# A change to a kernel

A Trainium2 kernel in raw Bass. Each change is traced through the code before it is run; then its result is given, and at the end why.

## The inputs

From the reference program:

~~~python
kernel_name = 'mk_rec_standalone_d1_rec_r8_6b59be'
_drawn_inputs = setup_inputs
def setup_inputs(seed: int=0):
    np.random.seed(seed)
    _w = jnp.asarray
    def _rec_inputs():
        import jax
        import jax.numpy as jnp
        _rk = jax.random.key(seed)
        r_user = jax.random.randint(jax.random.fold_in(_rk, 1), (2048,), 72, 499949, jnp.int32)
        r_item = jax.random.randint(jax.random.fold_in(_rk, 2), (2048,), 13, 99986, jnp.int32)
        return (r_user, r_item)
    r_user, r_item = _rec_inputs()
    def _L0_rec_setup():
        import jax, jax.numpy as jnp
        import numpy as np
        B = 2048
        USER_NUM = 62500
        ITEM_NUM = 12500
        D = 512
        DEEP = [512, 256, 128, 64]
        key = jax.random.key(seed)
        ks = jax.random.split(key, 12)
        s = 0.02
        inp = {'user': jax.random.randint(ks[0], (B,), 0, USER_NUM, dtype=jnp.int64 if jax.config.jax_enable_x64 else jnp.int32), 'item': jax.random.randint(ks[1], (B,), 0, ITEM_NUM, dtype=jnp.int64 if jax.config.jax_enable_x64 else jnp.int32), 'user_emb': jax.random.normal(ks[2], (USER_NUM, D // 2), dtype=jnp.float32) * s, 'item_emb': jax.random.normal(ks[3], (ITEM_NUM, D // 2), dtype=jnp.float32) * s, 'cw1': jax.random.normal(ks[4], (D,), dtype=jnp.float32) * s, 'cw2': jax.random.normal(ks[5], (D,), dtype=jnp.float32) * s, 'dW1': jax.random.normal(ks[6], (DEEP[0], DEEP[1]), dtype=jnp.float32) * s, 'db1': jnp.zeros((DEEP[1],), dtype=jnp.float32), 'dW2': jax.random.normal(ks[7], (DEEP[1], DEEP[2]), dtype=jnp.float32) * s, 'db2': jnp.zeros((DEEP[2],), dtype=jnp.float32), 'dW3': jax.random.normal(ks[8], (DEEP[2], DEEP[3]), dtype=jnp.float32) * s, 'db3': jnp.zeros((DEEP[3],), dtype=jnp.float32), 'Wo': jax.random.normal(ks[9], (D + DEEP[3], 1), dtype=jnp.float32) * s, 'bo': jnp.zeros((1,), dtype=jnp.float32)}
        return inp
    _L0_rec_all = _L0_rec_setup()
    _L0_rec_in = {k: v for k, v in _L0_rec_all.items() if k in ('user_emb', 'item_emb', 'cw1', 'cw2', 'dW1', 'db1', 'dW2', 'db2', 'dW3', 'db3', 'Wo', 'bo')}
    del _L0_rec_all
    return {'r_user': r_user, 'r_item': r_item, 'L0_rec_user_emb': _L0_rec_in['user_emb'], 'L0_rec_item_emb': _L0_rec_in['item_emb'], 'L0_rec_cw1': _L0_rec_in['cw1'], 'L0_rec_cw2': _L0_rec_in['cw2'], 'L0_rec_dW1': _L0_rec_in['dW1'], 'L0_rec_db1': _L0_rec_in['db1'], 'L0_rec_dW2': _L0_rec_in['dW2'], 'L0_rec_db2': _L0_rec_in['db2'], 'L0_rec_dW3': _L0_rec_in['dW3'], 'L0_rec_db3': _L0_rec_in['db3'], 'L0_rec_Wo': _L0_rec_in['Wo'], 'L0_rec_bo': _L0_rec_in['bo']}
def setup_inputs(seed=0):
    import zlib
    import numpy as np
    out = dict(_drawn_inputs(seed))
    spreads = {'L0_rec_db1': (0.0, 0.1), 'L0_rec_db2': (0.0, 0.1), 'L0_rec_db3': (0.0, 0.1)}
    factors = {'L0_rec_cw1': 27.056, 'L0_rec_cw2': 5.045, 'L0_rec_dW1': 8.0, 'L0_rec_dW2': 8.0}
    for name, (base, spread) in spreads.items():
        noise = np.random.default_rng([zlib.crc32(name.encode()), seed]).standard_normal(out[name].shape)
        drawn = base * np.exp(spread * noise) if base else spread * noise
        out[name] = jnp.asarray(drawn.astype(out[name].dtype))
    for name, factor in factors.items():
        out[name] = (out[name] * factor).astype(out[name].dtype)
    return out
~~~

## The kernel

This version passes the check below. Lines that stand in the diff are not repeated here, as marked.

~~~python
from contextlib import ExitStack
import concourse.bass as bass
from concourse import mybir
P = 128
def recommender(nc, user_ids, item_ids, user_emb, item_emb, cw1, cw2,
                dW1, db1, dW2, db2, dW3, db3, Wo, bo, scores):
    f32, f32r, i32 = mybir.dt.float32, mybir.dt.float32r, mybir.dt.int32
    ALU, ACT = mybir.AluOpType, mybir.ActivationFunctionType
    BATCH = user_ids.shape[0]
    HALF = user_emb.shape[1]
# ... lines 11 to 42 stand in the diff
        w2 = sb("w2", [P, C2, H2])
        w2_hi = sb("w2_hi", [P, C2, H2], f32r)
        w2_lo = sb("w2_lo", [P, C2, H2], f32r)
        w3 = sb("w3", [P, H3])
        R_DOT, R_B1, R_B2, R_B3, R_WOH = 0, DOTS * C1, DOTS * C1 + C2, DOTS * C1 + C2 + 1, DOTS * C1 + C2 + 2
        ROWS = R_WOH + 1
        vec_rows = sb("vec_rows", [P, P])
        vec = sb("vec", [P, ROWS])
        neg_b1 = sb("neg_b1", [P, C2])
# ... lines 52 to 101 stand in the diff
            sp.dma_start(vec_rows[R_B2:R_B3, :], row(db2)).then_inc(vec_landed, 16)
            sp.dma_start(vec_rows[R_DOT:R_DOT + C1, :], row(cw1)).then_inc(vec_landed, 16)
            sp.dma_start(vec_rows[R_DOT + C1:R_DOT + 2 * C1, :], row(cw2)).then_inc(vec_landed, 16)
# ... lines 105 to 112 stand in the diff
            sp.dma_start(scores.rearrange("(p t) -> p t", t=TILES), score[:, :]).then_inc(stored, 16)
            sp.wait_ge(stored, 16)
        @block.gpsimd
        def _(pool):
            pool.memset(ident[:, :], 0.0).then_inc(ident_zeroed, 1)
# ... lines 118 to 272 stand in the diff
            def vectors_to_columns():
                pe.wait_ge(vec_landed, 16 * 7)
                nc.tensor.transpose(h2p[:, 0:P], vec_rows[:, :], ident[:, :]).then_inc(vecT_done, 1)
            def fold_b1():
# ... lines 277 to 398 stand in the diff
def kernel(**inputs):
    import numpy as np
    import concourse.bacc as bacc
    from concourse.bass_utils import run_bass_kernel_spmd
    nc = bacc.Bacc("TRN2", target_bir_lowering=False, num_devices=1)
    arrays = {name: np.ascontiguousarray(inputs[name]) for name in INPUTS}
    args = [nc.dram_tensor(name, a.shape, mybir.dt.from_np(a.dtype), kind="ExternalInput").ap()
            for name, a in arrays.items()]
    batch = arrays["r_user"].shape[0]
    scores = nc.dram_tensor("scores", (batch,), mybir.dt.float32, kind="ExternalOutput").ap()
    recommender(nc, *args, scores)
    ran = run_bass_kernel_spmd(nc, [arrays], core_ids=[0])
    return ran.results[0]["scores"]
~~~

## The check

Each version is built for the chip and then run in the instruction-level simulator with its race detector on. The run must end, and the outputs must be finite and agree with the reference within bounds. A version can fail by a data race, a semaphore race, a deadlock, NaN or inf, wrong values, a read of memory that it has not written, or a refusal by the build. The simulator fills memory that was never written with NaN and refuses most reads of bytes that still belong to an earlier tile.

## Change 1, to the kernel above

~~~diff
--- before.py
+++ after.py
@@ -11,32 +11,39 @@
     D = 2 * HALF
     H1, H2, H3 = dW1.shape[1], dW2.shape[1], dW3.shape[1]
     TILES = BATCH // P
-    S = 2
-    N = S * P
-    BLOCKS = TILES // S
     CH = HALF // P
     C1 = D // P
     C2 = H1 // P
-    UNITS = 2 * BLOCKS
     TABLES = (user_emb, item_emb)
     DOTS = 3
+    Q = 32
+    BANK = 512
     WARM_UP = 14
-    Q = 32
+    SIZE = [2] + [4] * ((TILES - 4) // 4) + [2]
+    BLOCKS = len(SIZE)
+    FIRST = [sum(SIZE[:b]) for b in range(BLOCKS)]
+    LAST = BLOCKS - 1
+    def rows_of(b):
+        return SIZE[b] * P
+    def pieces(b, table):
+        per_table = SIZE[b] // 2
+        before = sum(SIZE[:b]) + table * per_table
+        return list(range(before, before + per_table))
     with ExitStack() as ctx:
         def sb(name, shape, dt=f32):
             return ctx.enter_context(nc.sbuf_tensor(name, shape, dt))
         def psum(name):
-            return ctx.enter_context(nc.psum_tensor(name, [P, 512], f32))
+            return ctx.enter_context(nc.psum_tensor(name, [P, BANK], f32))
         def sem(name):
             return ctx.enter_context(nc.semaphore(name))
         ids = sb("ids", [P, 2, TILES], i32)
         wrap = sb("wrap", [P, 2, TILES])
         wrapped = sb("wrapped", [P, 2, TILES])
         row_ids = sb("row_ids", [P, 2, TILES], i32)
-        x = sb("x", [P, UNITS, S, HALF])
-        xT = sb("xT", [P, UNITS, CH, N])
-        xT_hi = sb("xT_hi", [P, UNITS, CH, N], f32r)
-        xT_lo = sb("xT_lo", [P, UNITS, CH, N], f32r)
+        x = sb("x", [P, 2, TILES, HALF])
+        xT = sb("xT", [P, TILES * C1 * P])
+        xT_hi = sb("xT_hi", [P, TILES * C1 * P], f32r)
+        xT_lo = sb("xT_lo", [P, TILES * C1 * P], f32r)
         w1 = sb("w1", [P, C1, H1])
         w1_hi = sb("w1_hi", [P, C1, H1], f32r)
         w1_lo = sb("w1_lo", [P, C1, H1], f32r)
@@ -52,50 +59,56 @@
         b2_folded = sb("b2_folded", [P, 1])
         bo_all = sb("bo_all", [P, 1])
         dot_w = sb("dot_w", [P, C1, Q])
-        woh = sb("woh", [P, Q])
+        woh = sb("woh", [P, 2, 4])
+        pairs = sb("pairs", [P, 2, 4])
+        pick = sb("pick", [P, 4])
         ident = sb("ident", [P, P])
-        h1_hi = sb("h1_hi", [P, 2, C2, N], f32r)
-        h1_lo = sb("h1_lo", [P, 2, C2, N], f32r)
-        h2 = sb("h2", [P, 2, N])
-        h3 = sb("h3", [P, 2, N])
-        dots = sb("dots", [P, 2, P])
-        parts = sb("parts", [P, BLOCKS, S, 2, 4])
-        both = sb("both", [P, TILES, 4])
+        h1_hi = sb("h1_hi", [P, 2, C2, BANK], f32r)
+        h1_lo = sb("h1_lo", [P, 2, C2, BANK], f32r)
+        h2 = sb("h2", [P, 2, BANK])
+        h3 = sb("h3", [P, 2, BANK // 2])
+        dots = sb("dots", [P, 2, BANK])
+        rows = sb("rows", [P, TILES, 4])
         cross2 = sb("cross2", [P, TILES])
         cross = sb("cross", [P, TILES])
         score = sb("score", [P, TILES])
         tp = [psum("tp0"), psum("tp1")]
-        h1p = [[psum(f"h1p{buf}{n}") for n in range(C2)] for buf in range(2)]
-        h23_bank, dot_bank = psum("h23_bank"), psum("dot_bank")
-        h2p, h3p = h23_bank[:, 0:N], h23_bank[:, N:N + P]
-        last_part = h23_bank[:, N + P:N + P + S]
-        dotp, dotTp = dot_bank[:, 0:P], dot_bank[:, P:2 * P]
-        def dot_regions(b):
-            return (tp[0][:, 0:P], tp[0][:, P:2 * P]) if b == BLOCKS - 1 else (dotp, dotTp)
+        h1p = [psum("h1p0"), psum("h1p1"), psum("h1p2")]
+        h2p, dotp, mixed = psum("h2p"), psum("dotp"), psum("mixed")
+        h3p = mixed[:, 0:BANK // 2]
+        rowsp = [mixed[:, 256:272], mixed[:, 272:288]]
+        last_part = mixed[:, 288:290]
+        foldp = mixed[:, 290:291]
+        def of_piece(tile, k):
+            return tile[:, k * BANK:(k + 1) * BANK]
+        def chunk(tile, b, c):
+            start = FIRST[b] * C1 * P + c * rows_of(b)
+            return tile[:, start:start + rows_of(b)]
         ids_landed = [sem("user_ids_landed"), sem("item_ids_landed")]
-        vec_landed, w1_landed = sem("vec_landed"), sem("w1_landed")
+        vec_landed = sem("vec_landed")
+        w1_landed = [sem("w1_user_landed"), sem("w1_item_landed")]
         w2_landed, w3_landed, bo_landed = sem("w2_landed"), sem("w3_landed"), sem("bo_landed")
-        x_landed = [sem(f"x_landed{k}") for k in range(UNITS)]
+        x_landed = [[sem(f"x{table}_{t}_landed") for t in range(TILES)] for table in range(2)]
         wrap_done, ids_ready = sem("wrap_done"), sem("ids_ready")
-        vec_zeroed = sem("vec_zeroed")
-        zeroed, ident_zeroed, ident_ready = sem("zeroed"), sem("ident_zeroed"), sem("ident_ready")
+        vec_zeroed, zeroed = sem("vec_zeroed"), sem("zeroed")
+        ident_zeroed, ident_ready = sem("ident_zeroed"), sem("ident_ready")
+        pairs_ready, pick_ready = sem("pairs_ready"), sem("pick_ready")
         vecT_done, vec_ready, cols_ready = sem("vecT_done"), sem("vec_ready"), sem("cols_ready")
         fold_done, b2_ready = sem("fold_done"), sem("b2_ready")
         w1_hi_ready, w1_lo_ready = sem("w1_hi_ready"), sem("w1_lo_ready")
         w2_hi_ready, w2_lo_ready = sem("w2_hi_ready"), sem("w2_lo_ready")
         xT_done, hi_ready, whole_ready, lo_ready = sem("xT_done"), sem("hi_ready"), sem("whole_ready"), sem("lo_ready")
         h1_done, h1_hi_ready, h1_lo_ready = sem("h1_done"), sem("h1_hi_ready"), sem("h1_lo_ready")
-        h2_done, h2_ready, h3_done = sem("h2_done"), sem("h2_ready"), sem("h3_done")
-        h3a_ready, h3b_ready = sem("h3a_ready"), sem("h3b_ready")
-        dots_done, dots_ready, dotsT_done, parts_ready = sem("dots_done"), sem("dots_ready"), sem("dotsT_done"), sem("parts_ready")
-        both_ready, cross2_ready, cross_ready, score_ready = sem("both_ready"), sem("cross2_ready"), sem("cross_ready"), sem("score_ready")
-        last_dots_done, last_part_done, stored = sem("last_dots_done"), sem("last_part_done"), sem("stored")
+        h2_done, h2_ready, h3_done, h3_ready = sem("h2_done"), sem("h2_ready"), sem("h3_done"), sem("h3_ready")
+        dots_done, dots_ready = sem("dots_done"), sem("dots_ready")
+        rows_done, rows_kept = sem("rows_done"), sem("rows_kept")
+        cross2_ready, cross_ready, score_ready = sem("cross2_ready"), sem("cross_ready"), sem("score_ready")
+        last_part_done, stored = sem("last_part_done"), sem("stored")
         block = ctx.enter_context(nc.Block())
         @block.sync
         def _(sp):
             sp.dma_start(ids[:, 0, :], user_ids.rearrange("(p t) -> p t", t=TILES)).then_inc(ids_landed[0], 16)
-            sp.dma_start(ids[:, 1, :], item_ids.rearrange("(p t) -> p t", t=TILES)).then_inc(ids_landed[1], 16)
-            sp.dma_start(w1[:, :, :], dW1.rearrange("(c p) n -> p c n", p=P)).then_inc(w1_landed, 16)
+            sp.dma_start(w1[:, 0:CH, :], dW1[0:HALF, :].rearrange("(c p) n -> p c n", p=P)).then_inc(w1_landed[0], 16)
             row = lambda v: v.rearrange("(r n) -> r n", n=P)
             sp.wait_ge(vec_zeroed, 1)
             sp.dma_start(vec_rows[R_B1:R_B2, :], row(db1)).then_inc(vec_landed, 16)
@@ -105,8 +118,8 @@
             sp.dma_start(vec_rows[R_DOT + 2 * C1:R_B1, :], Wo[0:D, :].rearrange("(r n) o -> r (n o)", n=P)).then_inc(vec_landed, 16)
             sp.dma_start(vec_rows[R_B3:R_WOH, :].rearrange("a (r n) -> a r n", n=H3),
                          db3.rearrange("(a r n) -> a r n", a=1, r=1).to_broadcast([1, P // H3, H3])).then_inc(vec_landed, 16)
-            sp.dma_start(vec_rows[R_WOH:ROWS, 0:H3], Wo[D:D + H3, :].rearrange("(r n) o -> r (n o)", n=H3)).then_inc(vec_landed, 16)
-            sp.dma_start(w2[:, :, :], dW2.rearrange("(c p) n -> p c n", p=P)).then_inc(w2_landed, 16)
+            sp.dma_start(vec_rows[R_WOH:ROWS, :].rearrange("a (r n) -> a r n", n=H3),
+                         Wo[D:D + H3, :].rearrange("(a r n) o -> a r (n o)", a=1, r=1).to_broadcast([1, P // H3, H3])).then_inc(vec_landed, 16)
             sp.dma_start(w3[:, :], dW3).then_inc(w3_landed, 16)
             sp.dma_start(bo_all[:, :], bo.rearrange("(a n) -> a n", a=1).to_broadcast([P, 1])).then_inc(bo_landed, 16)
             sp.wait_ge(score_ready, 2)
@@ -118,155 +131,154 @@
             pool.wait_ge(ident_zeroed, 1)
             pool.affine_select(out=ident[:, :], in_=ident[:, :], compare_op=ALU.not_equal, fill=1.0,
                                base=0, pattern=[[-1, P]], channel_multiplier=1).then_inc(ident_ready, 1)
-            for k in range(UNITS):
-                if k < 2:
-                    pool.wait_ge(ids_ready, k + 1)
-                for s in range(S):
-                    t = (k // 2) * S + s
-                    pool.indirect_dma_start(
-                        out=x[:, k, s, :], out_offset=None, in_=TABLES[k % 2],
-                        in_offset=bass.IndirectOffsetOnAxis(ap=row_ids[:, k % 2, t:t + 1], axis=0),
-                    ).then_inc(x_landed[k], 16)
+            for b in range(BLOCKS):
+                for table in range(2):
+                    if b == 0:
+                        pool.wait_ge(ids_ready, table + 1)
+                    for t in range(FIRST[b], FIRST[b] + SIZE[b]):
+                        pool.indirect_dma_start(
+                            out=x[:, table, t, :], out_offset=None, in_=TABLES[table],
+                            in_offset=bass.IndirectOffsetOnAxis(ap=row_ids[:, table, t:t + 1], axis=0),
+                        ).then_inc(x_landed[table][t], 16)
         @block.scalar
         def _(act):
+            act.dma_start(ids[:, 1, :], item_ids.rearrange("(p t) -> p t", t=TILES)).then_inc(ids_landed[1], 16)
+            act.dma_start(w1[:, CH:C1, :], dW1[HALF:D, :].rearrange("(c p) n -> p c n", p=P)).then_inc(w1_landed[1], 16)
+            act.dma_start(w2[:, :, :], dW2.rearrange("(c p) n -> p c n", p=P)).then_inc(w2_landed, 16)
             act.preload_act_table(ACT.Relu)
-            act.wait_ge(w1_landed, 16)
-            nc.scalar.activation(w1_hi[:, :, :], w1[:, :, :], ACT.Copy).then_inc(w1_hi_ready, 1)
-            def hi_of(k):
-                act.wait_ge(xT_done, k + 1)
-                nc.scalar.activation(xT_hi[:, k, :, :], tp[k % 2][:, :], ACT.Copy).then_inc(hi_ready, 1)
-            def whole_of(k):
-                act.wait_ge(lo_ready, k + 1)
-                nc.scalar.activation(xT[:, k, :, :], tp[k % 2][:, :], ACT.Copy).then_inc(whole_ready, 1)
+            def hi_of(b, table):
+                for k in pieces(b, table):
+                    act.wait_ge(xT_done, k + 1)
+                    nc.scalar.activation(of_piece(xT_hi, k), tp[k % 2][:, :], ACT.Copy).then_inc(hi_ready, 1)
+            def whole_of(b, table):
+                for k in pieces(b, table):
+                    nc.scalar.activation(of_piece(xT, k), tp[k % 2][:, :], ACT.Copy).then_inc(whole_ready, 1)
+            def keep_dots(b):
+                act.wait_ge(dots_done, b + 1)
+                if b >= 2:
+                    act.wait_ge(rows_done, b - 1)
+                nc.scalar.activation(dots[:, b % 2, 0:rows_of(b)], dotp[:, 0:rows_of(b)], ACT.Copy).then_inc(dots_ready, 1)
             def keep_h2(b):
                 act.wait_ge(h2_done, b + 1)
                 if b == 0:
                     act.wait_ge(b2_ready, 1)
                 if b >= 2:
                     act.wait_ge(h3_done, b - 1)
-                nc.scalar.activation(h2[:, b % 2, :], h2p[:, 0:N], ACT.Relu, bias=b2_folded[:, 0:1]).then_inc(h2_ready, 1)
-            def keep_h3_first(b):
+                nc.scalar.activation(h2[:, b % 2, 0:rows_of(b)], h2p[:, 0:rows_of(b)], ACT.Relu,
+                                     bias=b2_folded[:, 0:1]).then_inc(h2_ready, 1)
+            def keep_h3(b):
                 act.wait_ge(h3_done, b + 1)
-                if b == 0:
-                    act.wait_ge(zeroed, 4)
-                if b >= 2:
-                    act.wait_ge(dots_done, b - 1)
-                nc.scalar.activation(h3[0:H3, b % 2, 0:P], h3p[0:H3, 0:P], ACT.Relu,
-                                     bias=vec[0:H3, R_B3:R_B3 + 1]).then_inc(h3a_ready, 1)
-            def keep_dots(b):
-                if b == BLOCKS - 1:
-                    act.wait_ge(last_dots_done, 1)
-                else:
-                    act.wait_ge(dots_done, b + 1)
-                if b >= 2:
-                    act.wait_ge(dotsT_done, b - 1)
-                nc.scalar.activation(dots[:, b % 2, :], dot_regions(b)[0], ACT.Copy).then_inc(dots_ready, 1)
-            hi_of(0)
+                if b >= 2:
+                    act.wait_ge(rows_done, b - 1)
+                nc.scalar.activation(h3[:, b % 2, 0:rows_of(b) // 2], h3p[:, 0:rows_of(b) // 2], ACT.Relu,
+                                     bias=vec[:, R_B3:R_B3 + 1]).then_inc(h3_ready, 1)
+            for table in range(2):
+                act.wait_ge(w1_landed[table], 16)
+                nc.scalar.activation(w1_hi[:, table * CH:(table + 1) * CH, :], w1[:, table * CH:(table + 1) * CH, :],
+                                     ACT.Copy).then_inc(w1_hi_ready, 1)
             act.wait_ge(w2_landed, 16)
             nc.scalar.activation(w2_hi[:, :, :], w2[:, :, :], ACT.Copy).then_inc(w2_hi_ready, 1)
-            whole_of(0)
+            act.wait_ge(vec_ready, 1)
+            hi_of(0, 0)
+            whole_of(0, 0)
             for b in range(BLOCKS):
-                if b >= 2:
-                    keep_dots(b - 2)
-                hi_of(2 * b + 1)
+                hi_of(b, 1)
+                whole_of(b, 1)
                 if b >= 1:
+                    keep_dots(b - 1)
                     keep_h2(b - 1)
-                whole_of(2 * b + 1)
-                if b + 1 < BLOCKS:
-                    hi_of(2 * b + 2)
+                if b < LAST:
+                    hi_of(b + 1, 0)
+                    whole_of(b + 1, 0)
                 if b >= 1:
-                    keep_h3_first(b - 1)
-                if b + 1 < BLOCKS:
-                    whole_of(2 * b + 2)
-            keep_dots(BLOCKS - 2)
-            keep_dots(BLOCKS - 1)
-            keep_h2(BLOCKS - 1)
-            keep_h3_first(BLOCKS - 1)
+                    keep_h3(b - 1)
+            keep_dots(LAST)
+            keep_h2(LAST)
+            keep_h3(LAST)
         @block.vector
         def _(dve):
             nc.vector.memset(vec_rows[:, :], 0.0).then_inc(vec_zeroed, 1)
             nc.vector.memset(dot_w[:, :, :], 0.0).then_inc(zeroed, 1)
-            nc.vector.memset(woh[:, :], 0.0).then_inc(zeroed, 1)
-            for buf in range(2):
-                nc.vector.memset(h3[H3:P, buf, :], 0.0).then_inc(zeroed, 1)
+            nc.vector.memset(woh[:, :, :], 0.0).then_inc(zeroed, 1)
             for table in range(2):
-                rows = TABLES[table].shape[0]
+                count = TABLES[table].shape[0]
                 dve.wait_ge(ids_landed[table], 16)
-                nc.vector.tensor_scalar(wrap[:, table, :], ids[:, table, :], 0.0, float(rows),
+                nc.vector.tensor_scalar(wrap[:, table, :], ids[:, table, :], 0.0, float(count),
                                         ALU.is_lt, ALU.mult).then_inc(wrap_done, 1)
                 dve.wait_ge(wrap_done, 2 * table + 1)
                 nc.vector.tensor_tensor(wrapped[:, table, :], wrap[:, table, :], ids[:, table, :], ALU.add).then_inc(wrap_done, 1)
                 dve.wait_ge(wrap_done, 2 * table + 2)
-                nc.vector.tensor_scalar(row_ids[:, table, :], wrapped[:, table, :], 0.0, float(rows - 1),
+                nc.vector.tensor_scalar(row_ids[:, table, :], wrapped[:, table, :], 0.0, float(count - 1),
                                         ALU.max, ALU.min).then_inc(ids_ready, 1)
+            dve.wait_ge(ident_ready, 1)
+            blocks_of_ident = ident[:, :].rearrange("p (c q) -> p c q", q=Q)
+            nc.vector.tensor_tensor(pairs[:, :, :], blocks_of_ident[:, 0:2, 0:4], blocks_of_ident[:, 2:4, 0:4], ALU.add).then_inc(pairs_ready, 1)
+            dve.wait_ge(pairs_ready, 1)
+            nc.vector.tensor_tensor(pick[:, :], pairs[:, 0, :], pairs[:, 1, :], ALU.add).then_inc(pick_ready, 1)
             def lo_of(k):
                 dve.wait_ge(hi_ready, k + 1)
-                nc.vector.tensor_tensor(xT_lo[:, k, :, :], tp[k % 2][:, :].rearrange("p (c n) -> p c n", c=CH),
-                                        xT_hi[:, k, :, :].bitcast(f32), ALU.subtract).then_inc(lo_ready, 1)
-            dve.wait_ge(w1_hi_ready, 1)
-            nc.vector.tensor_tensor(w1_lo[:, :, :], w1[:, :, :], w1_hi[:, :, :].bitcast(f32), ALU.subtract).then_inc(w1_lo_ready, 1)
+                nc.vector.tensor_tensor(of_piece(xT_lo, k), tp[k % 2][:, :], of_piece(xT_hi, k).bitcast(f32),
+                                        ALU.subtract).then_inc(lo_ready, 1)
+            def lo_of_table(b, table):
+                for k in pieces(b, table):
+                    lo_of(k)
+            for table in range(2):
+                dve.wait_ge(w1_hi_ready, table + 1)
+                nc.vector.tensor_tensor(w1_lo[:, table * CH:(table + 1) * CH, :], w1[:, table * CH:(table + 1) * CH, :],
+                                        w1_hi[:, table * CH:(table + 1) * CH, :].bitcast(f32), ALU.subtract).then_inc(w1_lo_ready, 1)
+            dve.wait_ge(w2_hi_ready, 1)
+            nc.vector.tensor_tensor(w2_lo[:, :, :], w2[:, :, :], w2_hi[:, :, :].bitcast(f32), ALU.subtract).then_inc(w2_lo_ready, 1)
             dve.wait_ge(vecT_done, 1)
             nc.vector.tensor_copy(vec[:, :], h2p[:, 0:ROWS]).then_inc(vec_ready, 1)
             dve.wait_ge(vec_ready, 1)
-            dve.wait_ge(zeroed, 4)
+            dve.wait_ge(zeroed, 2)
+            nc.vector.tensor_scalar(neg_b1[:, :], vec[:, R_B1:R_B2], -1.0, None, ALU.mult).then_inc(cols_ready, 1)
             nc.vector.tensor_copy(dot_w[:, :, 0:DOTS],
                                   vec[:, R_DOT:R_B1].rearrange("p (i c) -> p c i", c=C1)).then_inc(cols_ready, 1)
-            nc.vector.tensor_copy(woh[:, DOTS:DOTS + 1], vec[:, R_WOH:ROWS]).then_inc(cols_ready, 1)
-            nc.vector.tensor_scalar(neg_b1[:, :], vec[:, R_B1:R_B2], -1.0, None, ALU.mult).then_inc(cols_ready, 1)
-            dve.wait_ge(cols_ready, 3)
-            lo_of(0)
-            dve.wait_ge(w2_hi_ready, 1)
-            nc.vector.tensor_tensor(w2_lo[:, :, :], w2[:, :, :], w2_hi[:, :, :].bitcast(f32), ALU.subtract).then_inc(w2_lo_ready, 1)
-            def keep_h1(b):
-                for n in range(C2):
-                    dve.wait_ge(h1_done, C2 * b + n + 1)
-                    if b >= 2:
-                        dve.wait_ge(h2_done, b - 1)
-                    nc.vector.tensor_scalar(h1_hi[:, b % 2, n, :], h1p[b % 2][n][:, 0:N], neg_b1[:, n:n + 1], None,
-                                            ALU.max).then_inc(h1_hi_ready, 1)
-                    dve.wait_ge(h1_hi_ready, C2 * b + n + 1)
-                    nc.vector.scalar_tensor_tensor(h1_lo[:, b % 2, n, :], h1p[b % 2][n][:, 0:N], neg_b1[:, n:n + 1],
-                                                   h1_hi[:, b % 2, n, :].bitcast(f32),
-                                                   ALU.max, ALU.subtract).then_inc(h1_lo_ready, 1)
-            def keep_h3_second(b):
-                dve.wait_ge(h3_done, b + 1)
-                if b >= 2:
-                    dve.wait_ge(dots_done, b - 1)
-                nc.vector.tensor_scalar(h3[0:H3, b % 2, P:N], h3p[H3:P, 0:P], vec[H3:P, R_B3:R_B3 + 1], 0.0,
-                                        ALU.add, ALU.max).then_inc(h3b_ready, 1)
-            def keep_parts(b):
-                dve.wait_ge(dotsT_done, b + 1)
-                nc.vector.tensor_copy(parts[:, b, :, :, :],
-                                      dot_regions(b)[1].rearrange("p (s h q) -> p s h q", s=S, h=2)[:, :, :, 0:4]).then_inc(parts_ready, 1)
-            lo_of(1)
+            for half in range(2):
+                nc.vector.tensor_copy(woh[half * H3:(half + 1) * H3, half, DOTS:DOTS + 1],
+                                      vec[half * H3:(half + 1) * H3, R_WOH:ROWS]).then_inc(cols_ready, 1)
+            dve.wait_ge(cols_ready, 4)
+            lo_of_table(0, 0)
             dve.wait_ge(fold_done, 1)
-            nc.vector.tensor_tensor(b2_folded[:, :], h3p[:, 0:1], vec[:, R_B2:R_B3], ALU.add).then_inc(b2_ready, 1)
+            nc.vector.tensor_tensor(b2_folded[:, :], foldp, vec[:, R_B2:R_B3], ALU.add).then_inc(b2_ready, 1)
+            def keep_h1_hi(b, n):
+                dve.wait_ge(h1_done, C2 * b + n + 1)
+                if b >= 2:
+                    dve.wait_ge(h2_done, b - 1)
+                nc.vector.tensor_scalar(h1_hi[:, b % 2, n, 0:rows_of(b)], h1p[(C2 * b + n) % 3][:, 0:rows_of(b)],
+                                        neg_b1[:, n:n + 1], None, ALU.max).then_inc(h1_hi_ready, 1)
+            def keep_h1_lo(b, n):
+                dve.wait_ge(h1_hi_ready, C2 * b + n + 1)
+                nc.vector.scalar_tensor_tensor(h1_lo[:, b % 2, n, 0:rows_of(b)], h1p[(C2 * b + n) % 3][:, 0:rows_of(b)],
+                                               neg_b1[:, n:n + 1], h1_hi[:, b % 2, n, 0:rows_of(b)].bitcast(f32),
+                                               ALU.max, ALU.subtract).then_inc(h1_lo_ready, 1)
+            def keep_rows(b):
+                dve.wait_ge(rows_done, b + 1)
+                nc.vector.tensor_copy(rows[:, FIRST[b]:FIRST[b] + SIZE[b], :],
+                                      rowsp[b % 2][:, 0:4 * SIZE[b]].rearrange("p (t i) -> p t i", i=4)).then_inc(rows_kept, 1)
             for b in range(BLOCKS):
                 if b >= 2:
-                    keep_parts(b - 2)
-                if b >= 1:
-                    lo_of(2 * b + 1)
-                if b >= 1:
-                    keep_h3_second(b - 1)
-                if b + 1 < BLOCKS:
-                    lo_of(2 * b + 2)
-                keep_h1(b)
-            keep_parts(BLOCKS - 2)
-            keep_parts(BLOCKS - 1)
-            dve.wait_ge(parts_ready, BLOCKS)
-            of_tile = parts[:, :, :, :, :].rearrange("p b s h i -> p (b s) h i")
-            nc.vector.tensor_tensor(both[:, :, :], of_tile[:, :, 0, :], of_tile[:, :, 1, :], ALU.add).then_inc(both_ready, 1)
-            dve.wait_ge(both_ready, 1)
-            nc.vector.scalar_tensor_tensor(cross2[:, :], both[:, :, 1], 1.0, both[:, :, 2], ALU.add, ALU.mult).then_inc(cross2_ready, 1)
-            keep_h3_second(BLOCKS - 1)
+                    keep_rows(b - 2)
+                lo_of_table(b, 1)
+                keep_h1_hi(b, 0)
+                keep_h1_lo(b, 0)
+                keep_h1_hi(b, 1)
+                if b < LAST:
+                    lo_of_table(b + 1, 0)
+                keep_h1_lo(b, 1)
+            keep_rows(LAST - 1)
+            keep_rows(LAST)
+            dve.wait_ge(rows_kept, BLOCKS)
+            nc.vector.scalar_tensor_tensor(cross2[:, :], rows[:, :, 1], 1.0, rows[:, :, 2], ALU.add, ALU.mult).then_inc(cross2_ready, 1)
             dve.wait_ge(cross2_ready, 1)
-            nc.vector.scalar_tensor_tensor(cross[:, :], both[:, :, 0], 1.0, cross2[:, :], ALU.add, ALU.mult).then_inc(cross_ready, 1)
+            nc.vector.scalar_tensor_tensor(cross[:, :], rows[:, :, 0], 1.0, cross2[:, :], ALU.add, ALU.mult).then_inc(cross_ready, 1)
             dve.wait_ge(cross_ready, 1)
             dve.wait_ge(bo_landed, 16)
-            nc.vector.scalar_tensor_tensor(score[:, :], both[:, :, 3], bo_all[:, 0:1], cross[:, :], ALU.add, ALU.add).then_inc(score_ready, 1)
+            nc.vector.scalar_tensor_tensor(score[:, :], rows[:, :, 3], bo_all[:, 0:1], cross[:, :], ALU.add, ALU.add).then_inc(score_ready, 1)
             dve.wait_ge(last_part_done, 1)
             dve.wait_ge(score_ready, 1)
-            nc.vector.tensor_tensor(score[:, TILES - S:TILES], score[:, TILES - S:TILES], last_part, ALU.add).then_inc(score_ready, 1)
+            nc.vector.tensor_tensor(score[:, FIRST[LAST]:TILES], score[:, FIRST[LAST]:TILES], last_part, ALU.add).then_inc(score_ready, 1)
         @block.tensor
         def _(pe):
             mm = nc.tensor.matmul
@@ -277,122 +289,130 @@
                 pe.wait_ge(vec_ready, 1)
                 pe.wait_ge(w2_landed, 16)
                 for c in range(C2):
-                    last = mm(h3p, w2[:, c, :], vec[:, R_B1 + c:R_B1 + c + 1].to_broadcast([P, P]), start=(c == 0), stop=(c == C2 - 1))
+                    last = mm(foldp, w2[:, c, :], vec[:, R_B1 + c:R_B1 + c + 1], start=(c == 0), stop=(c == C2 - 1))
                 last.then_inc(fold_done, 1)
-            def transpose_unit(k):
-                pe.wait_ge(x_landed[k], 16 * S)
-                if k >= 2:
-                    pe.wait_ge(whole_ready, k - 1)
-                for s in range(S):
-                    for c in range(CH):
-                        last = nc.tensor.transpose(tp[k % 2][:, c * N + s * P:c * N + (s + 1) * P],
-                                                   x[:, k, s, c * P:(c + 1) * P], ident[:, :])
-                last.then_inc(xT_done, 1)
+            def transpose_table(b, table):
+                N = rows_of(b)
+                for k in pieces(b, table):
+                    if k >= 2:
+                        pe.wait_ge(lo_ready, k - 1)
+                        pe.wait_ge(whole_ready, k - 1)
+                    chunks = range(CH) if SIZE[b] == 2 else [k - pieces(b, table)[0]]
+                    for s in range(SIZE[b]):
+                        if k == pieces(b, table)[0]:
+                            pe.wait_ge(x_landed[table][FIRST[b] + s], 16)
+                        for place, c in enumerate(chunks):
+                            last = nc.tensor.transpose(tp[k % 2][:, place * N + s * P:place * N + (s + 1) * P],
+                                                       x[:, table, FIRST[b] + s, c * P:(c + 1) * P], ident[:, :])
+                    last.then_inc(xT_done, 1)
             def layer1_half(b, table):
-                k = 2 * b + table
-                pe.wait_ge(hi_ready, k + 1)
+                hi_of_chunk = [pieces(b, table)[0 if SIZE[b] == 2 else c] + 1 for c in range(CH)]
+                if b == 0:
+                    pe.wait_ge(w1_lo_ready, table + 1)
                 for n in range(C2):
-                    if table == 0 and n == C2 - 1 and b == 0:
-                        transpose_unit(1)
-                    if table == 0 and b >= 2:
-                        pe.wait_ge(h1_lo_ready, C2 * (b - 2) + n + 1)
+                    g = C2 * b + n
+                    if table == 0 and g >= 3:
+                        pe.wait_ge(h1_lo_ready, g - 2)
                     cols = slice(n * P, (n + 1) * P)
-                    out = h1p[b % 2][n][:, 0:N]
+                    out = h1p[g % 3][:, 0:rows_of(b)]
                     for c in range(CH):
                         wc = table * CH + c
-                        mm(out, w1_hi[:, wc, cols], xT_hi[:, k, c, :], start=(wc == 0), stop=False)
-                        mm(out, w1_lo[:, wc, cols], xT_hi[:, k, c, :], start=False, stop=False)
-                    pe.wait_ge(lo_ready, k + 1)
+                        if n == 0:
+                            pe.wait_ge(hi_ready, hi_of_chunk[c])
+                        mm(out, w1_hi[:, wc, cols], chunk(xT_hi, b, wc), start=(wc == 0), stop=False)
+                        mm(out, w1_lo[:, wc, cols], chunk(xT_hi, b, wc), start=False, stop=False)
                     for c in range(CH):
                         wc = table * CH + c
-                        last = mm(out, w1_hi[:, wc, cols], xT_lo[:, k, c, :], start=False, stop=(wc == C1 - 1))
+                        if n == 0:
+                            pe.wait_ge(lo_ready, hi_of_chunk[c])
+                        last = mm(out, w1_hi[:, wc, cols], chunk(xT_lo, b, wc), start=False, stop=(wc == C1 - 1))
                     if table == 1:
                         last.then_inc(h1_done, 1)
             def layer2_part(b, c):
-                if b == 0:
-                    pe.wait_ge(w2_lo_ready, 1)
-                    pe.wait_ge(b2_ready, 1)
-                else:
-                    pe.wait_ge(h3a_ready, b)
-                    pe.wait_ge(h3b_ready, b)
+                out = h2p[:, 0:rows_of(b)]
+                if c == 0:
+                    if b == 0:
+                        pe.wait_ge(w2_lo_ready, 1)
+                        pe.wait_ge(vec_ready, 1)
+                    else:
+                        pe.wait_ge(h2_ready, b)
                 pe.wait_ge(h1_hi_ready, C2 * b + c + 1)
-                mm(h2p, w2_hi[:, c, :], h1_hi[:, b % 2, c, :], start=(c == 0), stop=False)
-                mm(h2p, w2_lo[:, c, :], h1_hi[:, b % 2, c, :], start=False, stop=False)
+                mm(out, w2_hi[:, c, :], h1_hi[:, b % 2, c, 0:rows_of(b)], start=(c == 0), stop=False)
+                mm(out, w2_lo[:, c, :], h1_hi[:, b % 2, c, 0:rows_of(b)], start=False, stop=False)
                 pe.wait_ge(h1_lo_ready, C2 * b + c + 1)
-                last = mm(h2p, w2_hi[:, c, :], h1_lo[:, b % 2, c, :], start=False, stop=(c == C2 - 1))
+                last = mm(out, w2_hi[:, c, :], h1_lo[:, b % 2, c, 0:rows_of(b)], start=False, stop=(c == C2 - 1))
                 if c == C2 - 1:
                     last.then_inc(h2_done, 1)
             def dot_products(b):
                 if b == 0:
-                    pe.wait_ge(cols_ready, 3)
-                elif b < BLOCKS - 1:
-                    pe.wait_ge(parts_ready, b)
-                pe.wait_ge(whole_ready, 2 * b + 2)
-                for c in range(CH):
-                    for s in range(S):
-                        for table in range(2):
-                            q = Q * (2 * s + table)
-                            last = mm(dot_regions(b)[0][q:q + Q, :], dot_w[:, table * CH + c, :],
-                                      xT[:, 2 * b + table, c, s * P:(s + 1) * P],
-                                      start=(c == 0), stop=(c == CH - 1 and (table == 1 or b == BLOCKS - 1)))
-                if b == BLOCKS - 1:
-                    last.then_inc(last_dots_done, 1)
+                    pe.wait_ge(cols_ready, 4)
+                else:
+                    pe.wait_ge(dots_ready, b)
+                pe.wait_ge(whole_ready, pieces(b, 1)[-1] + 1)
+                for c in range(C1):
+                    last = mm(dotp[c * Q:(c + 1) * Q, 0:rows_of(b)], dot_w[:, c, :], chunk(xT, b, c), start=True, stop=True)
+                last.then_inc(dots_done, 1)
             def layer3(b):
                 if b == 0:
                     pe.wait_ge(w3_landed, 16)
+                else:
+                    pe.wait_ge(h3_ready, b)
                 pe.wait_ge(h2_ready, b + 1)
-                for s in range(S):
-                    last = mm(h3p[s * H3:(s + 1) * H3, 0:P], w3[:, :], h2[:, b % 2, s * P:(s + 1) * P], start=True, stop=True)
+                N = rows_of(b) // 2
+                for half in range(2):
+                    last = mm(h3p[half * H3:(half + 1) * H3, 0:N], w3[:, :], h2[:, b % 2, half * N:(half + 1) * N], start=True, stop=True)
                 last.then_inc(h3_done, 1)
-            def last_dot(b):
-                pe.wait_ge(h3a_ready, b + 1)
-                pe.wait_ge(h3b_ready, b + 1)
-                for s in range(S):
-                    q = Q * 2 * s
-                    last = mm(dotp[q:q + Q, 0:P], woh[:, :], h3[:, b % 2, s * P:(s + 1) * P], start=False, stop=True)
-                last.then_inc(dots_done, 1)
             def dots_to_rows(b):
+                if b == 0:
+                    pe.wait_ge(pick_ready, 1)
+                if b >= 2:
+                    pe.wait_ge(rows_kept, b - 1)
                 pe.wait_ge(dots_ready, b + 1)
-                nc.tensor.transpose(dot_regions(b)[1], dots[:, b % 2, :], ident[:, :]).then_inc(dotsT_done, 1)
+                for s in range(SIZE[b]):
+                    last = mm(rowsp[b % 2][:, 4 * s:4 * s + 4], dots[:, b % 2, s * P:(s + 1) * P], pick[:, :],
+                              start=True, stop=(b == LAST))
+                if b == LAST:
+                    last.then_inc(rows_done, 1)
+            def h3_to_rows(b):
+                pe.wait_ge(h3_ready, b + 1)
+                of_half = rowsp[b % 2][:, 0:4 * SIZE[b]].rearrange("p (h s i) -> p h s i", h=2, i=4)
+                for s in range(SIZE[b] // 2):
+                    last = mm(of_half[:, :, s, :], h3[:, b % 2, s * P:(s + 1) * P], woh[:, :, :], start=False, stop=True)
+                last.then_inc(rows_done, 1)
             def keep_warm(n):
                 for _ in range(n):
-                    mm(dotp, ident[:, :], ident[:, :], start=True, stop=True)
+                    mm(dotp[:, 0:P], ident[:, :], ident[:, :], start=True, stop=True)
             pe.wait_ge(ident_ready, 1)
             keep_warm(WARM_UP)
             vectors_to_columns()
-            transpose_unit(0)
+            transpose_table(0, 0)
             keep_warm(2)
-            pe.wait_ge(w1_lo_ready, 1)
             for b in range(BLOCKS):
                 layer1_half(b, 0)
+                if b == 0:
+                    fold_b1()
                 if b >= 2:
                     dots_to_rows(b - 2)
-                if b == 0:
-                    fold_b1()
-                else:
-                    transpose_unit(2 * b + 1)
+                    h3_to_rows(b - 2)
+                transpose_table(b, 1)
+                if b >= 1:
+                    dot_products(b - 1)
                     for c in range(C2):
                         layer2_part(b - 1, c)
-                    dot_products(b - 1)
-                if b + 1 < BLOCKS:
-                    transpose_unit(2 * b + 2)
+                layer1_half(b, 1)
+                if b < LAST:
+                    transpose_table(b + 1, 0)
                 if b >= 1:
                     layer3(b - 1)
-                layer1_half(b, 1)
-                if 1 <= b < BLOCKS - 1:
-                    last_dot(b - 1)
-            last_dot(BLOCKS - 2)
-            layer2_part(BLOCKS - 1, 0)
-            dot_products(BLOCKS - 1)
-            layer2_part(BLOCKS - 1, 1)
-            dots_to_rows(BLOCKS - 2)
-            dots_to_rows(BLOCKS - 1)
-            layer3(BLOCKS - 1)
-            pe.wait_ge(h3a_ready, BLOCKS)
-            pe.wait_ge(h3b_ready, BLOCKS)
-            for s in range(S):
-                last = mm(last_part[:, s:s + 1], h3[:, (BLOCKS - 1) % 2, s * P:(s + 1) * P], woh[:, DOTS:DOTS + 1], start=True, stop=True)
-            last.then_inc(last_part_done, 1)
+            layer2_part(LAST, 0)
+            dot_products(LAST)
+            layer2_part(LAST, 1)
+            dots_to_rows(LAST - 1)
+            h3_to_rows(LAST - 1)
+            dots_to_rows(LAST)
+            layer3(LAST)
+            pe.wait_ge(h3_ready, BLOCKS)
+            mm(last_part, h3[:, LAST % 2, 0:P], woh[:, :, DOTS], start=True, stop=True).then_inc(last_part_done, 1)
 INPUTS = ["r_user", "r_item", "L0_rec_user_emb", "L0_rec_item_emb", "L0_rec_cw1", "L0_rec_cw2",
           "L0_rec_dW1", "L0_rec_db1", "L0_rec_dW2", "L0_rec_db2", "L0_rec_dW3", "L0_rec_db3",
           "L0_rec_Wo", "L0_rec_bo"]
~~~

### Trace

1. The diff in order.
- Geometry: `S`, `N` and `UNITS` go; `SIZE = [2,4,4,4,2]`, `BLOCKS = 5`, `FIRST = [0,2,6,10,14]`, `TILES = 16`. `xT*` become flat; `h1_*`, `h2`, `h3` and `dots` widen; `woh`, `pairs`, `pick` and `rows` are new.
- PSUM: `tp0`, `tp1`, `h1p0..2`, `h2p`, `dotp` and `mixed`. `mixed` holds `h3p` 0:256, `rowsp` 256:288, `last_part` 288:290 and `foldp` 290.
- Semaphores: one per gathered tile, two for w1; `h3_ready`, `rows_done`, `rows_kept` and `pick_ready` are new.
- SP: w1 is split, item ids and w2 move to ACT, and the Wo tail is broadcast twice.
- Pool: gathers run by block, table and tile.
- ACT: pieces, `whole_of` without its `lo_ready` wait, `keep_dots`, `keep_h3`.
- DVE: pick matrix, pieced `lo_of`, `h1` over three banks, `keep_rows`.
- PE: pieced transposes, dots by quadrant, rows produced by matmul, new tail.

2. Does PSUM fit? Eight `[P, 512]` fp32 tensors occupy eight banks of 2 KiB. That is exactly the space. SBUF: the large ones are `x` 32 KiB and `xT`, `xT_hi`, `xT_lo` 32 KiB each, 128 KiB in all. The h1 pair adds 16 KiB and `h2`, `h3`, `dots` add 4, 2 and 4 KiB. Weights: w1 set 3 × 4 KiB, w2 set 3 × 1 KiB, so about 170 KiB. The total is well below 208 KiB.

3. Are the pieces numbered consistently? Block 0: table 0 gives `[0]`, table 1 `[1]`. Block 1: `[2,3]`, `[4,5]`. Block 4: before = 14, so `[14]`, `[15]`. `chunk(b=1, c=0)` starts at 2·4·128 = 1024 = piece 2's start; c = 1 starts at 1536 = piece 3. In block 0, c = 1 starts at 256, the second half of piece 0. The layouts match.

4. Are setup waits satisfied? `vec_landed` receives db1, db2, cw1, cw2, Wo head, db3 and Wo tail: seven increments, 16·7. `cols_ready` counts neg_b1, dot_w and two woh copies: 4. `zeroed` counts 2. ACT waits `vec_ready` after supplying both w1 and the w2 highs that DVE waits for first; PE supplies `vecT_done` before any transposed x. There is no cycle. `foldp` waits for `w2_landed`, and DVE reads it after `fold_done`; layer 1 of table 0 comes before the fold on PE and needs only `lo_of_table(0,0)`, which precedes the fold wait on DVE.

5. Are `tp` overwrites ordered? Piece k waits `lo_ready >= k-1` and `whole_ready >= k-1`, meaning piece k-2 has been read by both. For block 1 table 0, pieces 2 and 3 need wholes 0 and 1; ACT does `whole_of(0,1)` before `hi_of(1,0)`. Pieces 4 and 5 need wholes 2 and 3, done before `hi_of(1,1)`. Byte overwrites close.

6. Do two readers meet in a `tp` bank? The removed line is `act.wait_ge(lo_ready, k + 1)` in `whole_of`. For k = 0, ACT increments `hi_ready`, which starts DVE's `lo_of(0)` reading `tp[0][:, :]`; ACT then runs `whole_of(0,0)` reading `tp[0][:, :]` with no wait. Nothing orders the reads. The Trainium skill's PSUM page says ScalarE and VectorE must not touch one bank and quadrant together, reads against reads included. The bytes would be harmless under a byte-only test, but by the bank rule this is a conflict from the first piece on.

7. Is `h1p` safe? g = 3 reuses bank 0 and waits `h1_lo_ready >= 1`. The last, g = 9, waits 7, and g = 6 was the previous user of bank 0. SBUF `h1_hi[b%2]` waits `h2_done`. Closed.

8. Is `dotp` safe? `dot_products(b)` waits `dots_ready >= b`, the ACT read of the previous block; each c writes its own quadrant with `start=True`. `pick` sums the four identity blocks, so pick[p,i] is 1 for p mod 32 = i. The sum over partitions is right.

9. Who shares `mixed`? In iteration 2, PE runs `dots_to_rows(0)`, writing columns 256:264 after `dots_ready >= 1`. ACT's order in iteration 1 is `keep_dots(0)`, `keep_h2(0)`, `hi_of(2,0)`, `whole_of(2,0)`, `keep_h3(0)`. PE's `layer1_half(2,0)` waits only for highs, lows and h1 lows; none proves `keep_h3(0)` has finished reading `h3p` in the same bank. The wait on `h3_ready` comes only in `h3_to_rows`, after the writes.

10. Does the tail close its own sharing? PE ends `h3_to_rows(3)` with `rows_done` = 4, which releases DVE `keep_rows(3)` reading `rowsp[1]`. PE goes straight to `dots_to_rows(4)`: its waits are `rows_kept >= 3` and `dots_ready >= 5`. The first covers only `keep_rows(2)`. So a TensorE write at columns 256:264 and a VectorE read at 272:288 share bank and all four quadrants with no order between them. `layer3(4)` against `keep_rows(4)` is the same shape: it waits for `h3_ready >= 4` and `h2_ready >= 5` only.

11. Do the row groups keep their accumulation bits? `dots_to_rows(1)` issues s = 0..3, each `start=True`. By the skill's PSUM page a first matmul clears the bits of the whole bank in its quadrants. After s = 3 only columns 12:16 of the region have bits set. `h3_to_rows(1)` at s = 0 writes columns 0:4 and 8:12 with `start=False`; the bits are clear, so it overwrites. `woh` is zero in columns 0..2, so those three dot products become 0. Block 0 loses tile 0 likewise. On a chip these are finite wrong scores, independent of schedule.

12. Weighing. Step 6's unordered reads occur from the first piece, and steps 9 and 10 give write-against-read bank conflicts that no semaphore closes. Step 11 gives wrong values on a chip. The conflict is met from the first piece on, so it ranks first. The forecast is a race through a shared PSUM bank.

Verdict before the run: it fails with a data race (chance of passing: 15 in 100).

### Result

The version failed with a data race.

~~~text
PsumBankConflict: PSUM bank conflict (core 0): DVE READ(tp0) and the earlier Activation READ(tp0) both use PSUM bank 0, partitions 0-31, and nothing orders them: the earlier instruction is Activation instruction #8 and engine DVE is only synchronized with Activation instructions through #7.
Prior Instruction I-187 : ACT Activation out=[dt.float32@xT_set:[[8192, 128], [1, 512]]] in=[dt.float32@tp0_set:[[512, 128], [1, 512]], 0, 1, 0] func=ActivationFunctionType.Copy  update:S[whole_ready]++1
Current Instruction I-310 : DVE TensorTensor wait:S[hi_ready]>=1 out=[dt.float32r@xT_lo_set:[[8192, 128], [1, 512]]] in=[dt.float32@tp0_set:[[512, 128], [1, 512]], dt.float32@xT_hi_set:[[8192, 128], [1, 512]]] op=AluOpType.subtract  update:S[lo_ready]++1
~~~

## Trying a fix

Step 6 found it: `whole_of` reads `tp0` (I-187) while DVE `lo_of(0)` (I-310), released by `hi_ready` >= 1, reads it too; the lost `lo_ready` wait supplies the order. Steps 9 and 10 name the same slip in `mixed`, step 11 its cleared bits; all are mended here.

~~~diff
--- before.py
+++ after.py
@@ -153,4 +153,5 @@
             def whole_of(b, table):
                 for k in pieces(b, table):
+                    act.wait_ge(lo_ready, k + 1)
                     nc.scalar.activation(of_piece(xT, k), tp[k % 2][:, :], ACT.Copy).then_inc(whole_ready, 1)
             def keep_dots(b):
@@ -358,4 +359,5 @@
                 else:
                     pe.wait_ge(h3_ready, b)
+                    pe.wait_ge(rows_kept, b + 1 if b == LAST else b)
                 pe.wait_ge(h2_ready, b + 1)
                 N = rows_of(b) // 2
@@ -366,17 +368,16 @@
                 if b == 0:
                     pe.wait_ge(pick_ready, 1)
-                if b >= 2:
-                    pe.wait_ge(rows_kept, b - 1)
+                if b >= 1:
+                    pe.wait_ge(rows_kept, b)
+                if b < LAST:
+                    pe.wait_ge(h3_ready, b + 1)
                 pe.wait_ge(dots_ready, b + 1)
+                per_half = SIZE[b] // 2
                 for s in range(SIZE[b]):
-                    last = mm(rowsp[b % 2][:, 4 * s:4 * s + 4], dots[:, b % 2, s * P:(s + 1) * P], pick[:, :],
-                              start=True, stop=(b == LAST))
-                if b == LAST:
-                    last.then_inc(rows_done, 1)
-            def h3_to_rows(b):
-                pe.wait_ge(h3_ready, b + 1)
-                of_half = rowsp[b % 2][:, 0:4 * SIZE[b]].rearrange("p (h s i) -> p h s i", h=2, i=4)
-                for s in range(SIZE[b] // 2):
-                    last = mm(of_half[:, :, s, :], h3[:, b % 2, s * P:(s + 1) * P], woh[:, :, :], start=False, stop=True)
+                    out = rowsp[b % 2][:, 4 * s:4 * s + 4]
+                    last = mm(out, dots[:, b % 2, s * P:(s + 1) * P], pick[:, :], start=True, stop=(b == LAST))
+                    if b < LAST:
+                        half, place = s // per_half, s % per_half
+                        last = mm(out, h3[:, b % 2, place * P:(place + 1) * P], woh[:, half, :], start=False, stop=True)
                 last.then_inc(rows_done, 1)
             def keep_warm(n):
@@ -394,5 +395,4 @@
                 if b >= 2:
                     dots_to_rows(b - 2)
-                    h3_to_rows(b - 2)
                 transpose_table(b, 1)
                 if b >= 1:
@@ -409,5 +409,4 @@
             layer2_part(LAST, 1)
             dots_to_rows(LAST - 1)
-            h3_to_rows(LAST - 1)
             dots_to_rows(LAST)
             layer3(LAST)
~~~

Each `tp` piece is read in the order high, low, whole. In `mixed`, row writes wait for `h3_ready` and `rows_kept`, and `layer3` waits for `rows_kept`, so no two engines meet. Each row group now closes before the next `start=True`. The new risk is a cycle of waits: every awaited read stands earlier in its engine's order, and `rows_done` still reaches 5. An unseen fault in the many new access patterns remains possible. Chance of passing: 85 in 100.

The patched version passed the check.

The run confirms that the patched version passes the check; it was not run on a chip. The patch cures the fault. No run tested alone the hunks for `mixed`, so neither they nor the faults they answer are proven. Among other overlaps, it gives up the shared reading of a `tp` bank and the overlap of the last `layer3` with `keep_rows`; it also gives up the matmul that served two tiles. `pe.wait_ge(lo_ready, k - 1)` could now go, since `whole_ready` implies it.

## Why change 1 failed

By the Trainium skill's PSUM page, two engines may not use one bank and quadrant together, reads included. Before the change, ACT's own wait on DVE ordered the two reads; PE's waits protect only the next overwrite.

A chip could be harmed too: on trn2 the page measures that ScalarE-read against VectorE-read raises `PSUM_COLLISION`, mostly with wrong data. How far these two reads overlap there was not run.

The trace in hindsight. The forecast was right, and step 6 decided it.

Step 1 is false in two details. `h3` does not widen: it was `[P, 2, N]` with `N` = 256 and is now `[P, 2, BANK // 2]`, again 256. `woh` is not new: it was `[P, Q]` and is reshaped to `[P, 2, 4]`. Neither bears on the verdict.

Step 4 says "needs only `lo_of_table(0,0)`". `layer1_half(0, 0)` also waits for `w1_lo_ready` and `hi_ready` at 1, but `lo_ready` at 1 implies both, so the step's conclusion stands.

The result settles only step 6. The faults of steps 9, 10 and 11 stand in the printed code but were not run to a message. The patched version has none of them: `dots_to_rows` waits for `h3_ready` and `rows_kept`, `layer3` waits for `rows_kept`, and in every block but the last each tile's two products are summed before the next `start=True`; the last block's h3 product goes through `last_part`.

To carry over. When a change drops a wait between two engines that only read the same quadrant of a PSUM bank, check that some other wait orders those two reads. A wait before the next write to the bank does not.
